# A change to a kernel

A Trainium2 kernel in raw Bass. Each change is traced through the code before it is run; then its result is given, and at the end why.

## The inputs

The reference program's inputs, by name, type and shape:

~~~text
L0_attn_a_x: float32 [16, 256, 128]
L0_attn_a_w_q: float32 [16, 64, 128]
L0_attn_a_w_k: float32 [16, 64, 128]
L0_attn_a_w_v: float32 [16, 64, 128]
L0_attn_a_w_o: float32 [128, 1024]
L0_attn_b_Wq: float32 [128, 1024]
L0_attn_b_Wk: float32 [128, 1024]
L0_attn_b_Wv: float32 [128, 1024]
L0_attn_b_Wpost: float32 [1024, 128]
L0_ffn_Wr: float32 [128, 16]
L0_ffn_Wg: float32 [16, 128, 64]
L0_ffn_Wu: float32 [16, 128, 64]
L0_ffn_Wd: float32 [16, 64, 128]
L0_ffn_Sg: float32 [128, 128]
L0_ffn_Su: float32 [128, 128]
L0_ffn_Sd: float32 [128, 128]
~~~

## The kernel

This version passes the check below. Parts that the changes do not touch are left out, as marked.

~~~python
from contextlib import ExitStack
import concourse.bass as bass
from concourse import mybir
F32 = mybir.dt.float32
F32R = mybir.dt.float32r
BF16 = mybir.dt.bfloat16
I32 = mybir.dt.int32
ALU = mybir.AluOpType
ACT = mybir.ActivationFunctionType
AX = mybir.AxisListType
P = 128
BATCH, SEQ = 16, 256
TILES = SEQ // P
HEADS, DH = 16, 64
PAIRS = HEADS // 2
EXPERTS = 16
EPS = 1e-5
# ... lines 18 to 27 stand in the diff
FPAIRS = EXPERTS // 2
FBLOCKS = FPAIRS + 1
FLAG = 3
MISC_USES = 4
class Unit:
    def __init__(self, it, c, first=False, last=False, end=False):
        self.it, self.c, self.first, self.last, self.end = it, c, first, last, end
        self.par = c % 2
    def count(self, per, plus):
        return self.it * (2 * per) + (per * self.c + plus)
def wait(eng, sem, value):
    if isinstance(value, int) and value <= 0:
        return
    eng.wait_ge(sem, value)
def each_unit(eng, units, body):
    body(Unit(0, 0, first=True))
    with eng.Fori(0, (units - 2) // 2) as it:
        body(Unit(it, 1))
        body(Unit(it, 2))
    body(Unit((units - 2) // 2, 1, last=True))
def attention_stream(first, last):
# ... lines 49 to 82 stand in the diff
        def sb(name, shape, dt=F32):
            return ctx.enter_context(nc.sbuf_tensor(name, shape, dt))
        def sem(name):
            return ctx.enter_context(nc.semaphore(name))
        x = sb("x", [P, BATCH * TILES, P])
        ident = sb("ident", [P, P])
# ... lines 89 to 93 left out
        m_hi = sb("m_hi", [P, HEADS, P], F32R)
        m_lo = sb("m_lo", [P, HEADS, P], F32R)
        v_hi = sb("v_hi", [P, HEADS * DH], F32R)
        v_lo = sb("v_lo", [P, HEADS * DH], F32R)
        o_hi = sb("o_hi", [P, PAIRS, P], F32R)
        o_lo = sb("o_lo", [P, PAIRS, P], F32R)
        raw_b = sb("raw_b", [P, 4, HEADS * DH])
# ... lines 101 to 109 left out
        raw_r = sb("raw_r", [P, EXPERTS])
        xt_hi = sb("xt_hi", [P, 2, FTOK], F32R)
        xt_lo = sb("xt_lo", [P, 2, FTOK], F32R)
# ... lines 113 to 128 stand in the diff
        moments = sb("moments", [P, 3, FTILES])
        var = sb("var", [P, FTILES])
        newton = sb("newton", [P, 3, FTILES])
# ... lines 132 to 135 left out
        values = wide[:, :, :].rearrange("p (s t) n -> p s t n", s=2)
        flat = wide[:, :, :].rearrange("p a n -> p (a n)")
        silu = flat[:, 0:2 * FTOK].rearrange("p (r n) -> p r n", r=2)
        hid = flat[:, 2 * FTOK:5 * FTOK].rearrange("p (r n) -> p r n", r=3)
        fout_s = flat[:, 5 * FTOK:6 * FTOK]
# ... lines 141 to 147 stand in the diff
        loaded_a = sem("loaded_a")
        loaded_b = sem("loaded_b")
# ... lines 150 to 152 left out
        prep_made = sem("prep_made")
        prep_hi = sem("prep_hi")
# ... lines 155 to 162 stand in the diff
        xt_hi_done = sem("xt_hi_done")
        y_hi_done = sem("y_hi_done")
        exp_done = sem("exp_done")
        gelu_done = sem("gelu_done")
# ... lines 167 to 175 stand in the diff
        up_made = sem("up_made")
        spread_made = sem("spread_made")
# ... lines 178 to 186 left out
        gated = sem("gated")
        weighted = sem("weighted")
# ... lines 189 to 228 stand in the diff
        def misc_use(layer, unit, what):
            if unit is None:
                return FL * layer + ("x", "logits", "cw").index(what)
            if unit.end:
                return FL * (layer + 1) - 1
            if unit.first:
                return FL * layer + 3 + ("x", "logits", "cw").index(what)
            order = ("out",) if unit.last else ("x", "logits", "out", "cw")
            return unit.count(MISC_USES, FL * layer + 2 + order.index(what))
# ... lines 238 to 275 left out
        JOBS = [attention_jobs(0), ffn_jobs(), attention_jobs(1)]
        JOB_START = [0, len(JOBS[0]), len(JOBS[0]) + len(JOBS[1])]
        MADE_START = [0, len(JOBS[0]), len(JOBS[0])]
        def prep_pe(eng, stage):
            made = MADE_START[stage]
# ... lines 281 to 294 left out
        def job_source(stage, i):
            work, src, _, hi, _ = JOBS[stage][i]
# ... lines 297 to 301 left out
        def prep_act(eng, stage):
            made = MADE_START[stage]
            for i, (work, _, scale, hi, _) in enumerate(JOBS[stage]):
                if work is not None:
                    made += 1
                    eng.wait_ge(prep_made, made)
                eng.activation(hi, job_source(stage, i), ACT.Copy, scale=scale).then_inc(prep_hi, 1)
        def prep_dve(eng, stage):
            for i, (work, _, scale, hi, lo) in enumerate(JOBS[stage]):
                eng.wait_ge(prep_hi, JOB_START[stage] + i + 1)
                eng.scalar_tensor_tensor(out=lo, in0=job_source(stage, i), scalar=scale, in1=hi.bitcast(F32),
                                         op0=ALU.mult, op1=ALU.subtract).then_inc(prep_lo, 1)
# ... lines 314 to 330 left out
        def _(eng):
# ... lines 332 to 339 left out
            for w, part in enumerate((sg, su, sd)):
                eng.dma_start(raw_f[:, w, FPAIRS, :], part).then_inc(loaded_f, 16)
            eng.dma_start(raw_r[:, :], wr).then_inc(loaded_f, 16)
            for w, part in enumerate((wq_b, wk_b, wv_b)):
                eng.dma_start(raw_b[:, w, :], part).then_inc(loaded_b, 16)
# ... lines 345 to 352 left out
        def _(eng):
            eng.memset(ident[:, :], 0.0).then_inc(consts, 1)
# ... lines 355 to 360 left out
            for m in (ident, ident_b):
# ... lines 362 to 367 left out
            for part in range(3):
                view = select[:, :, :].rearrange("p a (g f) -> p a g f", g=2)
# ... lines 370 to 404 stand in the diff
                        k = unit.count(FBLOCKS, FUNITS * FBLOCKS * layer + f)
                        slot = (unit.par * FBLOCKS + f) % 3
                        eng.wait_ge(hid_hi_done, k + 1)
                        eng.tensor_tensor(hid_lo[:, slot, :], hid[:, slot, :], hid_hi[:, slot, :].bitcast(F32), ALU.subtract)\
# ... lines 409 to 413 left out
            pool_ffn(1)
        @block.scalar
# ... lines 416 to 488 stand in the diff
            def act_ffn(layer):
                def take_fx(unit, slot):
                    eng.wait_ge(misc_made, misc_use(layer, unit, "x") + 1)
                    eng.activation(xt_hi[:, slot, :], misc[:, :], ACT.Copy).then_inc(fxt_hi_done, 1)
                def router(unit):
                    eng.wait_ge(misc_free, misc_use(layer, unit, "logits") + 1)
                    eng.activation(prob_r[:, 1, :, :], prob_r[:, 0, :, :], ACT.Exp).then_inc(router_exp, 1)
                def take_cw(unit, slot):
                    use_no = misc_use(layer, unit, "cw")
                    eng.wait_ge(misc_made, use_no + 1)
                    eng.activation(cw_t[:, slot, :], misc_b[0:3 * EXPERTS, 0:FTOK], ACT.Copy).then_inc(misc_free, 1)
                def silus(unit, f):
                    k = unit.count(FBLOCKS, FUNITS * FBLOCKS * layer + f)
                    slot = (unit.par * FBLOCKS + f) % 2
                    eng.wait_ge(gate_made, k + 1)
                    wait(eng, gated, k - 1)
                    eng.activation(silu[:, slot, :], gate[slot][:, :], ACT.Silu).then_inc(silu_done, 1)
                def high(unit, f):
# ... lines 507 to 510 left out
                    else:
                        eng.wait_ge(weighted, unit.count(FPAIRS, FUNITS * FPAIRS * layer + f) + 1)
                    wait(eng, down_made, k - 2)
                    eng.activation(hid_hi[:, slot, :], hid[:, slot, :], ACT.Copy).then_inc(hid_hi_done, 1)
                def take_fout(unit):
                    slot = 1 - unit.par
                    eng.wait_ge(down_made, unit.count(FBLOCKS, FUNITS * FBLOCKS * layer))
                    eng.activation(fout_s, acc[slot][:, :], ACT.Copy).then_inc(fout_done, 1)
# ... lines 519 to 549 left out
            before_layer(eng, 1)
            act_ffn(1)
# ... lines 552 to 560 stand in the diff
                    eng.matmul(masked, ident_b[:, :], causal[:, :], start=False, stop=False, skip_group_check=True)
# ... lines 562 to 589 stand in the diff
                        q = slice(t * P, (t + 1) * P)
                        diagonal = None if layer else score[h % 2][:, t * SEQ + t * P:t * SEQ + (t + 1) * P]
                        last = three(dst, y_hi[:, h % 2, q], y_lo[:, h % 2, q], xt_hi[:, slot, 0:keys], xt_lo[:, slot, 0:keys],
                                     masked=diagonal)
# ... lines 594 to 662 stand in the diff
                                out(unit, unit.count(PAIRS, BATCH * PAIRS * layer))
# ... lines 664 to 674 stand in the diff
            def ffn(layer):
                def x_t(unit, number):
                    no = misc_use(layer, unit, "x")
                    wait(eng, misc_free, no)
                    eng.wait_ge(fxn_done, number)
                    for t in range(FTILES):
                        last = eng.transpose(misc[:, t * P:(t + 1) * P], xn[:, t, :], ident[:, :])
                    last.then_inc(misc_made, 1)
                def logits(unit, slot):
                    no = misc_use(layer, unit, "logits")
                    eng.wait_ge(misc_free, no)
                    for t in range(FTILES):
                        tok = slice(t * P, (t + 1) * P)
                        last = three(misc[:, t * EXPERTS:(t + 1) * EXPERTS], xt_hi[:, slot, tok], xt_lo[:, slot, tok],
                                     r_hi[:, :], r_lo[:, :])
                    last.then_inc(misc_made, 1)
                def cw_turned(unit, number):
                    no = misc_use(layer, unit, "cw")
                    eng.wait_ge(misc_free, no)
                    eng.wait_ge(cw_done, number)
# ... lines 695 to 698 left out
                def blocks(unit, f):
# ... lines 700 to 702 left out
                    wait(eng, silu_done, k - 1)
                    three(gate[b][:, :], g_hi[:, f, :], g_lo[:, f, :], *xs).then_inc(gate_made, 1)
                    wait(eng, gated, k - 1)
                    three(up[b][:, :], u_hi[:, f, :], u_lo[:, f, :], *xs).then_inc(up_made, 1)
                    if f < FPAIRS:
                        wait(eng, weighted, unit.count(FPAIRS, FUNITS * FPAIRS * layer + f))
# ... lines 709 to 718 left out
                def out_t(unit, number):
                    no = misc_use(layer, unit, "out")
                    eng.wait_ge(misc_free, no)
                    eng.wait_ge(fout_done, number)
# ... lines 723 to 728 left out
                def unit_work(unit):
                    for f in range(FBLOCKS):
                        if f == 0:
                            eng.wait_ge(misc_free, FL * layer + 3 if unit.first else unit.count(MISC_USES, FL * layer + 2))
# ... lines 733 to 765 left out
        def _(eng):
            class Chain:
                def __init__(self):
                    self.base, self.k = 0, 0
                def at(self, value):
# ... lines 771 to 776 left out
            def tiles_of(unit, ahead, tiles):
                if unit is None:
                    return x[:, 0:tiles, :]
                at = unit.count(tiles, ahead * tiles)
                return x[:, at:at + tiles, :] if isinstance(at, int) else x[:, bass.ds(at, tiles), :]
            def normalise(src, tiles, done):
# ... lines 783 to 793 left out
                v, r, a, b = var[:, 0:tiles], newton[:, 0, 0:tiles], newton[:, 1, 0:tiles], newton[:, 2, 0:tiles]
                chain.link(eng.tensor_scalar(v, both, EPS, None, ALU.add))
                chain.link(eng.tensor_scalar(a.bitcast(I32), v.bitcast(I32), 1, None, ALU.logical_shift_right))
                chain.link(eng.tensor_scalar(r.bitcast(I32), a.bitcast(I32), -1.0, float(0x5F3759DF), ALU.mult, ALU.add))
                for _ in range(3):
                    chain.link(eng.scalar_tensor_tensor(out=a, in0=r, scalar=-0.5, in1=r, op0=ALU.mult, op1=ALU.mult))
                    chain.link(eng.tensor_tensor(b, a, v, ALU.mult))
                    chain.link(eng.scalar_tensor_tensor(out=r, in0=b, scalar=1.5, in1=r, op0=ALU.add, op1=ALU.mult))
                for t in range(tiles):
                    last = eng.tensor_scalar(xn[:, t, :], src[:, t, :], mean[:, t:t + 1], r[:, t:t + 1],
                                             ALU.subtract, ALU.mult)
                last.then_inc(done, 1)
            NORM = 16
            def add_normalised(layer, unit, tiles, number):
                if layer:
# ... lines 809 to 874 stand in the diff
                normalise(tiles_of(None, 0, TILES), TILES, xn_done)
                add_normalised(layer, None, tiles_of(None, 0, TILES), BATCH * layer + 1)
# ... lines 877 to 913 stand in the diff
                def low_fx(unit, slot, number):
                    eng.wait_ge(fxt_hi_done, number)
                    eng.tensor_tensor(xt_lo[:, slot, :], misc[:, :], xt_hi[:, slot, :].bitcast(F32), ALU.subtract)\
                       .then_inc(misc_free, 1)
                def shift_logits(unit):
# ... lines 919 to 921 left out
                    eng.tensor_tensor(prob_r[:, 0, :, :], lg, wide_top(0), ALU.subtract).then_inc(misc_free, 1)
                def wide_top(i):
                    return top[:, i, :].unsqueeze(2).to_broadcast([P, FTILES, EXPERTS])
                e, p, key, kept = (prob_r[:, i, :, :] for i in (1, 0, 2, 3))
                def router_softmax(number):
                    eng.wait_ge(router_exp, number)
                    chain.link(eng.tensor_reduce(top[:, 0, :], e, AX.X, ALU.add))
# ... lines 929 to 940 left out
                def router_parts():
# ... lines 942 to 947 left out
                    eng.tensor_tensor(parts[2], kept, parts[1], ALU.subtract).then_inc(cw_done, 1)
                def hidden(unit, f):
# ... lines 950 to 954 left out
                    wait(eng, hid_lo_done, k - 2)
                    eng.tensor_tensor(hid[:, slot, :], up[b][:, :], silu[:, b, :], ALU.mult).then_inc(gated, 1)
                    if f < FPAIRS:
                        eng.wait_ge(spread_made, unit.count(FPAIRS, FUNITS * FPAIRS * layer + f) + 1)
                        eng.wait_ge(gated, k + 1)
                        eng.tensor_tensor(hid[:, slot, :], spread[:, :], hid[:, slot, :], ALU.mult).then_inc(weighted, 1)
# ... lines 961 to 1019 left out
def kernel(**inputs):
# ... lines 1021 to 1026 left out
    for name in _INS:
        a = _np.ascontiguousarray(inputs[name])
        arrays[f"in_{name}"] = a
        args.append(nc.dram_tensor(f"in_{name}", a.shape, _mybir.dt.from_np(a.dtype), kind="ExternalInput").ap())
# ... lines 1031 to 1034 left out
~~~

## The check

Each version is built for the chip and then run in the instruction-level simulator with its race detector on. The run must end, and the outputs must be finite and agree with the reference within bounds. A version can fail by a data race, a semaphore race, a deadlock, NaN or inf, wrong values, a read of memory that it has not written, or a refusal by the build. The simulator fills memory that was never written with NaN and refuses most reads of bytes that still belong to an earlier tile.

## Change 1, to the kernel above

~~~diff
--- before.py
+++ after.py
@@ -18,10 +18,9 @@
 SCALE = 1.0 / 8.0
 NEG = -3.0e38
 V_PARTS = 4
-PROLOGUE_USES = 1 + V_PARTS + 3
-USES = 1 + V_PARTS + HEADS + PAIRS + 2
-LAYER_USES = BATCH * USES
-END_USES = 3
+NEXT_USES = 1 + V_PARTS
+SIDE_USES = NEXT_USES + 2
+Y_AHEAD, S_AHEAD = 4, 3
 FTOK = 512
 FTILES = FTOK // P
 FUNITS = BATCH * SEQ // FTOK
@@ -49,34 +48,26 @@
     out = []
     for h in range(HEADS):
         step = [("probs_t", h)]
-        if h + 3 < HEADS or not last:
-            step.append(("y", h + 3))
-        pair_before = h % 2 == 0 and (h or not first)
-        if pair_before:
-            step.append(("rsum", h // 2 - 1))
-        if h + 2 < HEADS or not last:
-            step.append(("scores", h + 2))
-        if pair_before:
+        if h + Y_AHEAD < HEADS or not last:
+            step.append(("y", h + Y_AHEAD))
+        if h + S_AHEAD < HEADS or not last:
+            step.append(("scores", h + S_AHEAD))
+        if h % 2 == 0 and (h or not first):
             step.append(("av", h // 2 - 1))
-        if not first and h == 12:
+        if not first and h == 13:
             step.append(("out", 0))
-        if not first and h == 14:
+        if not first and h == 15:
             step.append(("out_t", 0))
-        if not last and h == 8:
+        if not last and h == 7:
             step.append(("x_t", 0))
-        if not last and 9 <= h < 9 + V_PARTS:
-            step.append(("v", h - 9))
+        if not last and 8 <= h < 8 + V_PARTS:
+            step.append(("v", h - 8))
         out.append(step)
     return out
-EPILOGUE = [("rsum", -1), ("av", -1), ("out", 0), ("out_t", 0)]
-PROLOGUE = [("x_t", 0)] + [("v", i) for i in range(V_PARTS)] + [("y", 0), ("y", 1), ("scores", 0), ("y", 2), ("scores", 1)]
-BANKED = ("x_t", "v", "y", "rsum", "out", "out_t")
-def use_positions(events):
-    out = {}
-    for e in events:
-        if e[0] in BANKED:
-            out[e] = len(out)
-    return out
+SPLITS = {2: 0, 3: 1, 4: 2, 6: 3, 7: 4, 8: 5, 10: 6, 11: 7}
+PROLOGUE = [("x_t", 0)] + [("v", i) for i in range(V_PARTS)]\
+    + [("y", 0), ("y", 1), ("scores", 0), ("y", 2), ("scores", 1), ("y", 3), ("scores", 2)]
+SIDE = ("x_t", "v", "out", "out_t")
 def build_program(nc, x_in, wq_a, wk_a, wv_a, wo_a, wq_b, wk_b, wv_b, wo_b, wr, wg, wu, wd, sg, su, sd, out):
     ctx = ExitStack()
     with ctx:
@@ -113,16 +104,14 @@
         wide = sb("wide", [P, 4, HEADS * DH])
         y_hi = sb("y_hi", [P, 2, SEQ], F32R)
         y_lo = sb("y_lo", [P, 2, SEQ], F32R)
-        probs = sb("probs", [P, 2, TILES, SEQ])
-        probs_t = sb("probs_t", [P, 4, TILES, SEQ])
+        probs = sb("probs", [P, 4, TILES, SEQ])
+        probs_t = sb("probs_t", [P, 4, TILES * SEQ])
         cat = sb("cat", [P, 2, PAIRS, SEQ])
         cat_hi = sb("cat_hi", [P, PAIRS, SEQ], F32R)
         cat_lo = sb("cat_lo", [P, PAIRS, SEQ], F32R)
-        rsum = sb("rsum", [P, 2, SEQ])
-        sums = sb("sums", [P, 2, HEADS, TILES])
-        negmax = sb("negmax", [P, 2, HEADS, TILES])
-        rec = sb("rec", [P, 2, TILES, 2])
-        rec_wide = sb("rec_wide", [P, 2, TILES, 2, DH])
+        sums = sb("sums", [P, 4, TILES])
+        negmax = sb("negmax", [P, 4, TILES])
+        rec = sb("rec", [P, 4, TILES])
         out_s = sb("out_s", [P, SEQ])
         xn = sb("xn", [P, FTILES, P])
         stats = sb("stats", [P, FTILES, 6])
@@ -141,7 +130,8 @@
         hid_hi = cat_hi[:, :, :].rearrange("p a n -> p (a n)")[:, 0:3 * FTOK].rearrange("p (r n) -> p r n", r=3)
         hid_lo = cat_lo[:, :, :].rearrange("p a n -> p (a n)")[:, 0:3 * FTOK].rearrange("p (r n) -> p r n", r=3)
         banks = [ctx.enter_context(nc.psum_tensor(f"bank{i}", [P, 512], F32)) for i in range(8)]
-        proj, score, turn, heads_out = banks[0:2], banks[2:4], banks[4:6], banks[6:8]
+        proj, score, turn, side = banks[0:2], banks[2:4], banks[4:6], banks[7]
+        heads_out = banks[6]
         gate, up, spread, misc, acc = banks[0:2], banks[2:4], banks[4], banks[5], banks[6:8]
         misc_b = misc[:, :].bitcast(BF16)
         loaded_x = sem("loaded_x")
@@ -155,8 +145,10 @@
         prep_lo = sem("prep_lo")
         prep_turned = sem("prep_turned")
         dve_chain = sem("dve_chain")
-        proj_made = sem("proj_made")
-        proj_free = [sem("proj_free0"), sem("proj_free1")]
+        side_made = sem("side_made")
+        side_free = sem("side_free")
+        y_made = sem("y_made")
+        y_lo_done = sem("y_lo_done")
         score_made = sem("score_made")
         turn_made = sem("turn_made")
         heads_made = sem("heads_made")
@@ -167,9 +159,9 @@
         xn_done = sem("xn_done")
         max_done = sem("max_done")
         turn_done = sem("turn_done")
-        rec_small = sem("rec_small")
         rec_done = sem("rec_done")
-        norm_done = sem("norm_done")
+        scaled = sem("scaled")
+        heads_taken = sem("heads_taken")
         cat_hi_done = sem("cat_hi_done")
         cat_lo_done = sem("cat_lo_done")
         gate_made = sem("gate_made")
@@ -189,40 +181,24 @@
         cw_done = sem("cw_done")
         hid_lo_done = sem("hid_lo_done")
         block = ctx.enter_context(nc.Block())
-        def use(layer, unit, pos):
+        POS = {(f, l): [e for s in attention_stream(f, l) for e in s if e[0] in SIDE]
+               for f, l in ((True, False), (False, False), (False, True))}
+        def side_use(layer, unit, event):
+            start = LAYER_USES * layer
             if unit is None:
-                m, turns = LAYER_USES * layer + pos, 0
-            elif unit.first:
-                m, turns = LAYER_USES * layer + PROLOGUE_USES + pos, 0
-            else:
-                m, turns = LAYER_USES * layer + PROLOGUE_USES - END_USES + USES * unit.c + pos, unit.it * USES
-            return m % 2, m // 2 + turns, m + turns * 2
-        def mark(layer, unit, pos):
-            bank, before, m = use(layer, unit, pos)
-            return bank, before + 1, m + 1
-        POS = {(f, l): use_positions([e for s in attention_stream(f, l) for e in s])
-               for f, l in ((True, False), (False, False), (False, True))}
-        POS_PRO = use_positions(PROLOGUE)
-        POS_EPI = use_positions(EPILOGUE)
-        def pos_of(unit, event):
-            return POS[(unit.first, unit.last)][event]
-        def mark_of(layer, unit, event):
-            if unit is None:
-                return mark(layer, None, POS_PRO[event])
+                return start + PROLOGUE.index(event)
             if unit.end:
-                m = LAYER_USES * (layer + 1) - END_USES + POS_EPI[event]
-                return m % 2, m // 2 + 1, m + 1
-            return mark(layer, unit, pos_of(unit, event))
-        def y_mark(layer, unit, h):
-            if h > 2:
-                return mark_of(layer, unit, ("y", h))
+                return start + LAYER_USES - 2 + (event[0] == "out_t")
+            pos = POS[(unit.first, unit.last)].index(event)
             if unit.first:
-                return mark_of(layer, None, ("y", h))
-            return mark(layer, unit, -1)
+                return start + NEXT_USES + pos
+            return unit.count(SIDE_USES, start + 2 * NEXT_USES - SIDE_USES + pos)
+        LAYER_USES = BATCH * SIDE_USES
         def before_layer(eng, layer):
-            if layer >= 0:
-                bank, frees, _ = mark_of(layer, END, ("out_t", 0))
-                eng.wait_ge(proj_free[bank], frees)
+            eng.wait_ge(side_free, LAYER_USES * (layer + 1))
+        def turned(layer, k, q):
+            at = (k * TILES + q - (0 if layer else k)) * P
+            return slice(at, at + P)
         END = Unit(BATCH // 2, 0, end=True)
         FEND = Unit(FUNITS // 2, 0, end=True)
         FL = FUNITS * MISC_USES
@@ -370,35 +346,47 @@
                 eng.affine_select(out=view, in_=view, compare_op=ALU.not_equal, fill=1.0, base=-EXPERTS * part,
                                   pattern=[[-2, FPAIRS], [-1, 2], [0, DH]], channel_multiplier=1).then_inc(consts, 1)
                 eng.wait_ge(consts, 9 + EXPERTS + part + 1)
+            def scale(layer, unit, h):
+                n = unit.count(HEADS, BATCH * HEADS * layer + h)
+                eng.wait_ge(rec_done, n + 1)
+                if layer:
+                    last = eng.tensor_tensor(probs[:, h % 4, :, :], probs[:, h % 4, :, :],
+                                             rec[:, h % 4, :].unsqueeze(2).to_broadcast([P, TILES, SEQ]), ALU.mult)
+                else:
+                    for t in range(TILES):
+                        part = probs[:, h % 4, t, 0:(t + 1) * P]
+                        last = eng.tensor_tensor(part, part, rec[:, h % 4, t:t + 1].to_broadcast([P, (t + 1) * P]), ALU.mult)
+                last.then_inc(scaled, 1)
             def split(layer, unit, c, wait_out):
                 b = unit.count(PAIRS, BATCH * PAIRS * layer + c - PAIRS)
                 slot = 1 - unit.par
                 if layer == 0:
-                    eng.wait_ge(norm_done, b + 1)
+                    eng.wait_ge(heads_taken, b + 1)
                 else:
                     eng.wait_ge(gelu_done, unit.count(2, -2 + c // 4 + 1))
                 if wait_out is not None:
-                    eng.wait_ge(proj_made, wait_out)
+                    eng.wait_ge(side_made, wait_out)
                 eng.tensor_tensor(cat_hi[:, c, :], cat[:, slot, c, :], zero[:, :].to_broadcast([P, SEQ]), ALU.subtract).then_inc(cat_hi_done, 1)
                 eng.wait_ge(cat_hi_done, b + 1)
                 eng.tensor_tensor(cat_lo[:, c, :], cat[:, slot, c, :], cat_hi[:, c, :].bitcast(F32), ALU.subtract)\
                    .then_inc(cat_lo_done, 1)
             def pool_attention(layer):
+                for h in range(S_AHEAD - 1):
+                    scale(layer, Unit(0, 0), h)
                 def unit_work(unit):
-                    for p in range(PAIRS):
-                        if not unit.first and 1 <= p <= 4:
-                            for c in (2 * p - 2, 2 * p - 1):
-                                out_before = None
-                                if c == 0:
-                                    pos = POS[(False, False)][("out", 0)] - USES
-                                    out_before = mark(layer, unit, pos)[2]
-                                    if isinstance(unit.it, int) and 2 * unit.it + unit.c < 2:
-                                        out_before = None
-                                split(layer, unit, c, out_before)
+                    for h in range(HEADS):
+                        if h + S_AHEAD - 1 < HEADS or not unit.last:
+                            scale(layer, unit, h + S_AHEAD - 1)
+                        if not unit.first and h in SPLITS:
+                            c = SPLITS[h]
+                            out_before = None
+                            if c == 0 and not (isinstance(unit.it, int) and 2 * unit.it + unit.c < 2):
+                                out_before = side_use(layer, unit, ("out", 0)) - SIDE_USES + 1
+                            split(layer, unit, c, out_before)
                 each_unit(eng, BATCH, unit_work)
+                last = Unit(BATCH // 2 - 1, 1, last=True)
                 for c in range(PAIRS):
-                    last = Unit(BATCH // 2 - 1, 1, last=True)
-                    split(layer, END, c, mark_of(layer, last, ("out", 0))[2] if c == 0 else None)
+                    split(layer, END, c, side_use(layer, last, ("out", 0)) + 1 if c == 0 else None)
             def pool_ffn(layer):
                 def unit_work(unit):
                     for f in range(FBLOCKS):
@@ -416,73 +404,69 @@
         def _(eng):
             eng.dma_start(raw_a[:, 2, :].rearrange("p (j d) -> p j d", d=P), wv_a.rearrange("(j g) v d -> (g v) j d", g=2)).then_inc(loaded_a, 16)
             eng.dma_start(raw_a[:, 3, :], wo_a).then_inc(loaded_a, 16)
-            def take_x(layer, unit, number, xt_slot):
-                bank, _, made = mark_of(layer, unit, ("x_t", 0))
-                eng.wait_ge(proj_made, made)
-                eng.activation(xt_hi[:, xt_slot, 0:SEQ], proj[bank][:, 0:SEQ], ACT.Copy).then_inc(xt_hi_done, 1)
+            def take_x(layer, unit, slot):
+                eng.wait_ge(side_made, side_use(layer, unit, ("x_t", 0)) + 1)
+                eng.activation(xt_hi[:, slot, 0:SEQ], side[:, 0:SEQ], ACT.Copy).then_inc(xt_hi_done, 1)
             def take_v(layer, unit, i, slot):
-                bank, _, made = mark_of(layer, unit, ("v", i))
-                eng.wait_ge(proj_made, made)
-                eng.activation(values[:, slot, i // 2, (i % 2) * 512:(i % 2 + 1) * 512], proj[bank][:, :], ACT.Copy)\
-                   .then_inc(proj_free[bank], 1)
+                eng.wait_ge(side_made, side_use(layer, unit, ("v", i)) + 1)
+                eng.activation(values[:, slot, i // 2, (i % 2) * 512:(i % 2 + 1) * 512], side[:, :], ACT.Copy)\
+                   .then_inc(side_free, 1)
             def take_y(layer, unit, h):
-                bank, _, made = mark_of(layer, unit, ("y", h))
-                eng.wait_ge(proj_made, made)
-                eng.activation(y_hi[:, h % 2, :], proj[bank][:, 0:SEQ], ACT.Copy).then_inc(y_hi_done, 1)
+                n = unit.count(HEADS, BATCH * HEADS * layer + h)
+                eng.wait_ge(y_made, n + 1)
+                eng.activation(y_hi[:, h % 2, :], proj[h % 2][:, 0:SEQ], ACT.Copy).then_inc(y_hi_done, 1)
             def exps(layer, unit, h):
                 n = unit.count(HEADS, BATCH * HEADS * layer + h)
-                slot = (unit.par + h // HEADS) % 2
-                hh = h % HEADS
                 eng.wait_ge(max_done, n + 1)
                 for t in range(TILES):
                     keys = SEQ if layer else (t + 1) * P
-                    last = eng.activation(probs[:, h % 2, t, 0:keys], score[h % 2][:, t * SEQ:t * SEQ + keys], ACT.Exp,
-                                          bias=negmax[:, slot, hh, t:t + 1], accum_out=sums[:, slot, hh, t:t + 1])
+                    last = eng.activation(probs[:, h % 4, t, 0:keys], score[h % 2][:, t * SEQ:t * SEQ + keys], ACT.Exp,
+                                          bias=negmax[:, h % 4, t:t + 1], accum_out=sums[:, h % 4, t:t + 1])
                 last.then_inc(exp_done, 1)
-            def take_rsum(layer, unit, p):
-                bank, _, made = mark_of(layer, unit, ("rsum", p))
-                eng.wait_ge(proj_made, made)
-                wait(eng, norm_done, unit.count(PAIRS, BATCH * PAIRS * layer + p - 1))
-                eng.activation(rsum[:, p % 2, :], proj[bank][:, 0:SEQ], ACT.Copy).then_inc(proj_free[bank], 1)
+            def take_heads(layer, unit, p):
+                eng.wait_ge(heads_made, unit.count(PAIRS, BATCH * PAIRS * layer + p) + 1)
+                if p == 0:
+                    wait(eng, cat_lo_done, unit.count(PAIRS, BATCH * PAIRS * layer - PAIRS))
+                slot = unit.par if p >= 0 else 1 - unit.par
+                eng.activation(cat[:, slot, p % PAIRS, :], heads_out[:, 0:SEQ], ACT.Copy).then_inc(heads_taken, 1)
             def gelu(unit):
                 slot = 1 - unit.par
-                eng.wait_ge(norm_done, unit.count(PAIRS, BATCH * PAIRS))
+                eng.wait_ge(heads_taken, unit.count(PAIRS, BATCH * PAIRS))
                 for half in range(2):
                     part = cat[:, slot, 4 * half:4 * half + 4, :]
                     eng.activation(part, part, ACT.Gelu).then_inc(gelu_done, 1)
             def take_out(layer, unit):
-                bank, _, made = mark_of(layer, unit, ("out", 0))
-                eng.wait_ge(proj_made, made)
-                eng.activation(out_s[:, :], proj[bank][:, 0:SEQ], ACT.Copy).then_inc(proj_free[bank], 1)
+                eng.wait_ge(side_made, side_use(layer, unit, ("out", 0)) + 1)
+                eng.activation(out_s[:, :], side[:, 0:SEQ], ACT.Copy).then_inc(side_free, 1)
             def act_attention(layer):
                 start = Unit(0, 0, first=True)
-                take_x(layer, None, 0, 0)
-                take_v(layer, None, 0, 0)
-                take_v(layer, None, 2, 0)
-                take_y(layer, None, 0)
-                take_y(layer, None, 1)
-                exps(layer, start, 0)
-                take_y(layer, None, 2)
-                exps(layer, start, 1)
+                take_x(layer, None, 0)
+                for i in range(0, V_PARTS, 2):
+                    take_v(layer, None, i, 0)
+                for e, i in PROLOGUE:
+                    if e == "y":
+                        take_y(layer, start, i)
+                    elif e == "scores":
+                        exps(layer, start, i)
                 def unit_work(unit):
                     for h, step in enumerate(attention_stream(unit.first, unit.last)):
-                        if ("y", h + 3) in step:
-                            take_y(layer, unit, h + 3)
-                        if ("rsum", h // 2 - 1) in step:
-                            take_rsum(layer, unit, h // 2 - 1)
-                        if ("scores", h + 2) in step:
-                            exps(layer, unit, h + 2)
+                        if ("y", h + Y_AHEAD) in step:
+                            take_y(layer, unit, h + Y_AHEAD)
+                        if ("scores", h + S_AHEAD) in step:
+                            exps(layer, unit, h + S_AHEAD)
+                        if ("av", h // 2 - 1) in step:
+                            take_heads(layer, unit, h // 2 - 1)
                         if layer and not unit.first and h == 1:
                             gelu(unit)
                         if ("out", 0) in step:
                             take_out(layer, unit)
                         if ("x_t", 0) in step:
-                            take_x(layer, unit, 1, 1 - unit.par)
-                        for i in (0, 2):
+                            take_x(layer, unit, 1 - unit.par)
+                        for i in range(V_PARTS):
                             if ("v", i) in step:
                                 take_v(layer, unit, i, 1 - unit.par)
                 each_unit(eng, BATCH, unit_work)
-                take_rsum(layer, END, -1)
+                take_heads(layer, END, -1)
                 if layer:
                     gelu(END)
                 take_out(layer, END)
@@ -552,9 +536,7 @@
         @block.tensor
         def _(eng):
             def claim(layer, unit, event):
-                bank, frees, _ = mark_of(layer, unit, event)
-                wait(eng, proj_free[bank], frees - 1)
-                return proj[bank]
+                wait(eng, side_free, side_use(layer, unit, event))
             def three(dst, a_hi, a_lo, b_hi, b_lo, start=True, stop=True, masked=None):
                 eng.matmul(dst, a_hi, b_hi, start=start, stop=False)
                 if masked is not None:
@@ -562,28 +544,29 @@
                 eng.matmul(dst, a_hi, b_lo, start=False, stop=False)
                 return eng.matmul(dst, a_lo, b_hi, start=False, stop=stop)
             def attention(layer):
-                def x_t(unit, slot, number):
-                    bank = claim(layer, unit, ("x_t", 0))
+                def x_t(unit, number):
+                    claim(layer, unit, ("x_t", 0))
                     eng.wait_ge(xn_done, number)
                     for t in range(TILES):
-                        last = eng.transpose(bank[:, t * P:(t + 1) * P], xn[:, t, :], ident[:, :])
-                    last.then_inc(proj_made, 1)
+                        last = eng.transpose(side[:, t * P:(t + 1) * P], xn[:, t, :], ident[:, :])
+                    last.then_inc(side_made, 1)
                 def v(unit, i, slot):
-                    bank = claim(layer, unit, ("v", i))
-                    if i == 0:
-                        b, frees, _ = mark_of(layer, unit, ("x_t", 0))
-                        eng.wait_ge(proj_free[b], frees)
+                    claim(layer, unit, ("v", i))
                     tok = slice((i // 2) * P, (i // 2 + 1) * P)
                     cols = slice((i % 2) * 512, (i % 2 + 1) * 512)
-                    three(bank[:, :], xt_hi[:, slot, tok], xt_lo[:, slot, tok], v_hi[:, cols], v_lo[:, cols])\
-                        .then_inc(proj_made, 1)
-                def y(unit, h, slot):
-                    bank = claim(layer, unit, ("y", h))
-                    three(bank[:, 0:SEQ], m_hi[:, h % HEADS, :], m_lo[:, h % HEADS, :],
-                          xt_hi[:, slot, 0:SEQ], xt_lo[:, slot, 0:SEQ]).then_inc(proj_made, 1)
-                def scores(mark_y, h, slot):
-                    b, frees, _ = mark_y
-                    eng.wait_ge(proj_free[b], frees)
+                    three(side[:, :], xt_hi[:, slot, tok], xt_lo[:, slot, tok], v_hi[:, cols], v_lo[:, cols])\
+                        .then_inc(side_made, 1)
+                def y(unit, h):
+                    n = unit.count(HEADS, BATCH * HEADS * layer + h)
+                    slot = (unit.par + h // HEADS) % 2
+                    wait(eng, y_lo_done, n - 1)
+                    three(proj[h % 2][:, 0:SEQ], m_hi[:, h % HEADS, :], m_lo[:, h % HEADS, :],
+                          xt_hi[:, slot, 0:SEQ], xt_lo[:, slot, 0:SEQ]).then_inc(y_made, 1)
+                def scores(unit, h):
+                    n = unit.count(HEADS, BATCH * HEADS * layer + h)
+                    slot = (unit.par + h // HEADS) % 2
+                    eng.wait_ge(y_lo_done, n + 1)
+                    wait(eng, exp_done, n - 1)
                     for t in range(TILES):
                         keys = SEQ if layer else (t + 1) * P
                         dst = score[h % 2][:, t * SEQ:t * SEQ + keys]
@@ -594,69 +577,58 @@
                     last.then_inc(score_made, 1)
                 def probs_turned(unit, h):
                     n = unit.count(HEADS, BATCH * HEADS * layer + h)
-                    eng.wait_ge(exp_done, n + 1)
+                    eng.wait_ge(scaled, n + 1)
                     wait(eng, turn_done, n - 1)
                     for k in range(TILES):
                         for q in range(TILES):
                             if layer or k <= q:
-                                last = eng.transpose(turn[h % 2][:, k * SEQ + q * P:k * SEQ + (q + 1) * P],
-                                                     probs[:, h % 2, q, k * P:(k + 1) * P], ident[:, :])
+                                last = eng.transpose(turn[h % 2][:, turned(layer, k, q)],
+                                                     probs[:, h % 4, q, k * P:(k + 1) * P], ident[:, :])
                     last.then_inc(turn_made, 1)
-                def rsums(unit, p):
-                    g = unit.count(PAIRS, BATCH * PAIRS * layer + p)
-                    bank = claim(layer, unit, ("rsum", p))
-                    eng.wait_ge(rec_done, g + 1)
-                    for t in range(TILES):
-                        last = eng.transpose(bank[:, t * P:(t + 1) * P],
-                                             rec_wide[:, p % 2, t, :, :].rearrange("p a n -> p (a n)"), ident[:, :])
-                    last.then_inc(proj_made, 1)
                 def av(unit, p):
+                    wait(eng, heads_taken, unit.count(PAIRS, BATCH * PAIRS * layer + p))
                     eng.wait_ge(turn_done, unit.count(HEADS, BATCH * HEADS * layer + 2 * p + 2))
                     slot = unit.par if p >= 0 else 1 - unit.par
                     for k in range(TILES):
                         q0 = 0 if layer else k * P
                         for g in range(2):
                             h = (2 * p + g) % HEADS
-                            last = eng.matmul(heads_out[p % 2][DH * g:DH * g + DH, q0:SEQ],
+                            last = eng.matmul(heads_out[DH * g:DH * g + DH, q0:SEQ],
                                               values[:, slot, k, h * DH:(h + 1) * DH],
-                                              probs_t[:, h % 4, k, q0:SEQ], start=(k == 0), stop=(k == TILES - 1),
+                                              probs_t[:, h % 4, turned(layer, k, q0 // P).start:turned(layer, k, TILES - 1).stop], start=(k == 0), stop=(k == TILES - 1),
                                               skip_group_check=True)
                     last.then_inc(heads_made, 1)
                 def out(unit, b):
-                    bank = claim(layer, unit, ("out", 0))
+                    claim(layer, unit, ("out", 0))
                     eng.wait_ge(cat_lo_done, b)
                     for j in range(PAIRS):
-                        last = three(bank[:, 0:SEQ], o_hi[:, j, :], o_lo[:, j, :], cat_hi[:, j, :], cat_lo[:, j, :],
+                        last = three(side[:, 0:SEQ], o_hi[:, j, :], o_lo[:, j, :], cat_hi[:, j, :], cat_lo[:, j, :],
                                      start=(j == 0), stop=(j == PAIRS - 1))
-                    last.then_inc(proj_made, 1)
+                    last.then_inc(side_made, 1)
                 def out_t(unit):
-                    bank = claim(layer, unit, ("out_t", 0))
-                    b, frees, _ = mark_of(layer, unit, ("out", 0))
-                    eng.wait_ge(proj_free[b], frees)
+                    claim(layer, unit, ("out_t", 0))
                     for t in range(TILES):
-                        last = eng.transpose(bank[:, t * P:(t + 1) * P], out_s[:, t * P:(t + 1) * P], ident[:, :])
-                    last.then_inc(proj_made, 1)
+                        last = eng.transpose(side[:, t * P:(t + 1) * P], out_s[:, t * P:(t + 1) * P], ident[:, :])
+                    last.then_inc(side_made, 1)
                 start = Unit(0, 0, first=True)
                 for e, i in PROLOGUE:
                     if e == "x_t":
-                        x_t(None, 0, BATCH * layer + 1)
+                        x_t(None, BATCH * layer + 1)
                     elif e == "v":
                         v(None, i, 0)
                     elif e == "y":
-                        y(None, i, 0)
+                        y(start, i)
                     else:
-                        scores(mark_of(layer, None, ("y", i)), i, 0)
+                        scores(start, i)
                 def unit_work(unit):
                     for step in attention_stream(unit.first, unit.last):
                         for e, i in step:
                             if e == "probs_t":
                                 probs_turned(unit, i)
                             elif e == "y":
-                                y(unit, i, (unit.par + i // HEADS) % 2)
+                                y(unit, i)
                             elif e == "scores":
-                                scores(y_mark(layer, unit, i), i, (unit.par + i // HEADS) % 2)
-                            elif e == "rsum":
-                                rsums(unit, i)
+                                scores(unit, i)
                             elif e == "av":
                                 av(unit, i)
                             elif e == "out":
@@ -664,11 +636,10 @@
                             elif e == "out_t":
                                 out_t(unit)
                             elif e == "x_t":
-                                x_t(unit, 1 - unit.par, unit.count(1, BATCH * layer + 2))
+                                x_t(unit, unit.count(1, BATCH * layer + 2))
                             else:
                                 v(unit, i, 1 - unit.par)
                 each_unit(eng, BATCH, unit_work)
-                rsums(END, -1)
                 av(END, -1)
                 out(END, BATCH * PAIRS * (layer + 1))
                 out_t(END)
@@ -809,66 +780,41 @@
                     eng.wait_ge(xn_done, number)
                     chain.link(eng.tensor_tensor(tiles, tiles, xn[:, 0:TILES, :], ALU.add))
             def low_x(layer, unit, slot, number):
-                bank, _, made = mark_of(layer, unit, ("x_t", 0))
                 eng.wait_ge(xt_hi_done, number)
-                eng.tensor_tensor(xt_lo[:, slot, 0:SEQ], proj[bank][:, 0:SEQ], xt_hi[:, slot, 0:SEQ].bitcast(F32),
-                                  ALU.subtract).then_inc(proj_free[bank], 1)
+                eng.tensor_tensor(xt_lo[:, slot, 0:SEQ], side[:, 0:SEQ], xt_hi[:, slot, 0:SEQ].bitcast(F32),
+                                  ALU.subtract).then_inc(side_free, 1)
             def take_v(layer, unit, i, slot):
-                bank, _, made = mark_of(layer, unit, ("v", i))
-                eng.wait_ge(proj_made, made)
-                eng.tensor_copy(values[:, slot, i // 2, (i % 2) * 512:(i % 2 + 1) * 512], proj[bank][:, :])\
-                   .then_inc(proj_free[bank], 1)
+                eng.wait_ge(side_made, side_use(layer, unit, ("v", i)) + 1)
+                eng.tensor_copy(values[:, slot, i // 2, (i % 2) * 512:(i % 2 + 1) * 512], side[:, :])\
+                   .then_inc(side_free, 1)
             def low_y(layer, unit, h):
-                n = (unit or Unit(0, 0)).count(HEADS, BATCH * HEADS * layer + h)
-                bank, _, _ = mark_of(layer, unit, ("y", h))
+                n = unit.count(HEADS, BATCH * HEADS * layer + h)
                 eng.wait_ge(y_hi_done, n + 1)
-                eng.tensor_tensor(y_lo[:, h % 2, :], proj[bank][:, 0:SEQ], y_hi[:, h % 2, :].bitcast(F32),
-                                  ALU.subtract).then_inc(proj_free[bank], 1)
+                eng.tensor_tensor(y_lo[:, h % 2, :], proj[h % 2][:, 0:SEQ], y_hi[:, h % 2, :].bitcast(F32),
+                                  ALU.subtract).then_inc(y_lo_done, 1)
             def maxima(layer, unit, h):
                 n = unit.count(HEADS, BATCH * HEADS * layer + h)
-                slot = (unit.par + h // HEADS) % 2
-                hh = h % HEADS
                 eng.wait_ge(score_made, n + 1)
                 if layer:
-                    last = eng.tensor_reduce(negmax[:, slot, hh, :], score[h % 2][:, :].rearrange("p (t k) -> p t k", t=TILES),
+                    last = eng.tensor_reduce(negmax[:, h % 4, :], score[h % 2][:, :].rearrange("p (t k) -> p t k", t=TILES),
                                              AX.X, ALU.max, negate=True)
                 else:
                     for t in range(TILES):
-                        last = eng.tensor_reduce(negmax[:, slot, hh, t:t + 1], score[h % 2][:, t * SEQ:t * SEQ + (t + 1) * P],
+                        last = eng.tensor_reduce(negmax[:, h % 4, t:t + 1], score[h % 2][:, t * SEQ:t * SEQ + (t + 1) * P],
                                                  AX.X, ALU.max, negate=True)
                 last.then_inc(max_done, 1)
-            def reciprocals(layer, unit, p):
-                eng.wait_ge(exp_done, unit.count(HEADS, BATCH * HEADS * layer + 2 * p + 2))
-                g = unit.count(PAIRS, BATCH * PAIRS * layer + p)
-                eng.reciprocal(rec[:, p % 2, :, :], sums[:, unit.par, 2 * p:2 * p + 2, :].rearrange("p h t -> p t h"))\
-                   .then_inc(rec_small, 1)
-                eng.wait_ge(rec_small, g + 1)
-                eng.tensor_copy(rec_wide[:, p % 2, :, :, :], rec[:, p % 2, :, :].unsqueeze(3).to_broadcast([P, TILES, 2, DH]))\
-                   .then_inc(rec_done, 1)
+            def reciprocals(layer, unit, h):
+                eng.wait_ge(exp_done, unit.count(HEADS, BATCH * HEADS * layer + h) + 1)
+                eng.reciprocal(rec[:, h % 4, :], sums[:, h % 4, :]).then_inc(rec_done, 1)
             def take_probs(layer, unit, h):
                 n = unit.count(HEADS, BATCH * HEADS * layer + h)
                 eng.wait_ge(turn_made, n + 1)
-                if layer:
-                    last = eng.tensor_copy(probs_t[:, h % 4, :, :].rearrange("p t k -> p (t k)"), turn[h % 2][:, :])
-                else:
-                    eng.tensor_copy(probs_t[:, h % 4, 0, :], turn[h % 2][:, 0:SEQ])
-                    last = eng.tensor_copy(probs_t[:, h % 4, 1, P:SEQ], turn[h % 2][:, SEQ + P:2 * SEQ])
-                last.then_inc(turn_done, 1)
-            def norm(layer, unit, p):
-                g = unit.count(PAIRS, BATCH * PAIRS * layer + p)
-                bank, frees, _ = mark_of(layer, unit, ("rsum", p))
-                eng.wait_ge(proj_free[bank], frees)
-                eng.wait_ge(heads_made, g + 1)
-                if p == 0:
-                    wait(eng, cat_lo_done, unit.count(PAIRS, BATCH * PAIRS * layer - PAIRS))
-                slot = unit.par if p >= 0 else 1 - unit.par
-                eng.tensor_tensor(cat[:, slot, p % PAIRS, :], heads_out[p % 2][:, 0:SEQ], rsum[:, p % 2, :], ALU.mult)\
-                   .then_inc(norm_done, 1)
+                cols = turned(layer, TILES - 1, TILES - 1).stop
+                eng.tensor_copy(probs_t[:, h % 4, 0:cols], turn[h % 2][:, 0:cols]).then_inc(turn_done, 1)
             def add_out(layer, unit, tiles):
-                bank, _, made = mark_of(layer, unit, ("out_t", 0))
-                eng.wait_ge(proj_made, made)
-                eng.tensor_tensor(tiles, tiles, proj[bank][:, 0:SEQ].rearrange("p (t d) -> p t d", t=TILES), ALU.add)\
-                   .then_inc(proj_free[bank], 1)
+                eng.wait_ge(side_made, side_use(layer, unit, ("out_t", 0)) + 1)
+                eng.tensor_tensor(tiles, tiles, side[:, 0:SEQ].rearrange("p (t d) -> p t d", t=TILES), ALU.add)\
+                   .then_inc(side_free, 1)
             def dve_attention(layer, links):
                 start = Unit(0, 0, first=True)
                 chain.at(links)
@@ -877,37 +823,33 @@
                 per = NORM + layer
                 assert chain.k == per
                 low_x(layer, None, 0, BATCH * layer + 1)
-                take_v(layer, None, 1, 0)
-                take_v(layer, None, 3, 0)
-                low_y(layer, None, 0)
-                low_y(layer, None, 1)
-                maxima(layer, start, 0)
-                low_y(layer, None, 2)
-                maxima(layer, start, 1)
+                for i in range(1, V_PARTS, 2):
+                    take_v(layer, None, i, 0)
+                for e, i in PROLOGUE:
+                    if e == "y":
+                        low_y(layer, start, i)
+                    elif e == "scores":
+                        maxima(layer, start, i)
+                        if i:
+                            reciprocals(layer, start, i - 1)
                 def unit_work(unit):
                     for h, step in enumerate(attention_stream(unit.first, unit.last)):
-                        if h % 2:
-                            reciprocals(layer, unit, h // 2)
                         take_probs(layer, unit, h)
-                        if ("y", h + 3) in step:
-                            low_y(layer, unit, h + 3)
-                        if ("scores", h + 2) in step:
-                            maxima(layer, unit, h + 2)
-                        if ("av", h // 2 - 1) in step:
-                            norm(layer, unit, h // 2 - 1)
-                        if h == 6 and not unit.last:
+                        if ("y", h + Y_AHEAD) in step:
+                            low_y(layer, unit, h + Y_AHEAD)
+                        if h + S_AHEAD - 1 < HEADS or not unit.last:
+                            reciprocals(layer, unit, h + S_AHEAD - 1)
+                        if ("scores", h + S_AHEAD) in step:
+                            maxima(layer, unit, h + S_AHEAD)
+                        if h == 5 and not unit.last:
                             chain.at(unit.count(per, links + per))
                             normalise(tiles_of(unit, 1, TILES), TILES, xn_done)
                             add_normalised(layer, unit, tiles_of(unit, 1, TILES), unit.count(1, BATCH * layer + 2))
                         if ("x_t", 0) in step:
                             low_x(layer, unit, 1 - unit.par, unit.count(1, BATCH * layer + 2))
-                        for i in (1, 3):
-                            if ("v", i) in step:
-                                take_v(layer, unit, i, 1 - unit.par)
                         if ("out_t", 0) in step:
                             add_out(layer, unit, tiles_of(unit, -1, TILES))
                 each_unit(eng, BATCH, unit_work)
-                norm(layer, END, -1)
                 add_out(layer, END, x[:, (BATCH - 1) * TILES:BATCH * TILES, :])
                 return links + per * BATCH
             def dve_ffn(layer, links):
~~~

### Trace

1. Hunks in order.
- Constants: `NEXT_USES` 5, `SIDE_USES` 7, `Y_AHEAD` 4, `S_AHEAD` 3.
- `attention_stream`: y and scores further ahead, rsum gone, x_t at h=7, v at 8..11, out 13, out_t 15; `SPLITS`, longer `PROLOGUE`.
- SBUF: `probs`, `sums`, `negmax`, `rec` get 4 slots; `rsum`, `rec_wide` go.
- PSUM: `side` = bank 7, `heads_out` = bank 6 alone.
- Semaphores: `side_made`, `side_free`, `y_made`, `y_lo_done`, `scaled`, `heads_taken` replace `proj_made`, `proj_free`, `rec_small`, `norm_done`.
- `side_use`, `before_layer`, `turned`.
- Pool: new `scale`; `split` waits.
- ScalarE: `take_heads` replaces `take_rsum`; all four v parts in the loop.
- TensorE: `claim`, `y`, `scores`, `probs_turned`, `av`.
- VectorE: `reciprocals` per head, one-copy `take_probs`, `norm` removed.

2. Side-use counts. Per layer: prologue 5, first unit 5, 14 middle units × 7, last 2, END 2 = 112 = `LAYER_USES`. First unit: positions 5..9. Sequence 1: 7·1 + (10 − 7 + pos) = 10..16. Sequence 15: 7·14 + 7 + 3 + pos = 108, 109. END: 110, 111. Contiguous. Each use has one free: `low_x`, `take_v`, `take_out`, `add_out`. In the prologue ScalarE frees parts 0, 2 and VectorE parts 1, 3; in the loop ScalarE frees all.

3. Can different increments meet `side_free`? `claim` for use m waits `side_free >= m`, and the free of use m needs `side_made >= m + 1`, so increments form a chain. `claim` of v 0 waits for `low_x`, and `claim` of out_t for `take_out`, which replaces the removed extra waits. The dropped guard `if layer >= 0` matters only for a call with −1, which would become `wait_ge(side_free, 0)`; the callers are mostly left out.

4. `y` bank and `y_hi`/`y_lo`. y(n) waits `y_lo_done >= n - 1`, meaning `low_y(n-2)`, which follows `take_y(n-2)`; `proj[h % 2]` is free. Does `take_y(n)` overwrite `y_hi[:, n % 2]` under scores(n−2)? At step h TensorE issues y(h+4); scores(h+2) was issued at step h−1. In the prologue y2 follows scores 0, y3 follows scores 1, y4 follows scores 2. The Trainium skill, TensorE: Matmul & The Clock Gate, states that matmuls start and end in program order, so `y_made >= n + 1` covers it.

5. Score banks. scores(n) waits `exp_done >= n - 1`: exps(n−2) is done, and it waited on maxima(n−2). Both readers of `score[h % 2]` are closed by that line.

6. Slot reuse modulo 4. exps(n), at step n−3, writes `probs[n % 4]` and `sums`. probs_t(n−4) was issued at step n−4, ahead of scores(n) on TensorE, and exps(n) waits `max_done`, which waits `score_made`. probs_t(n−4) waited `scaled >= n - 3`, which waited `rec_done`, so the reads of `sums` and `rec` for n−4 are done. `reciprocals(n)` waits `exp_done >= n + 1`, inheriting that chain. maxima(n) over `negmax`: scores(n) waited on exps(n−2), later than exps(n−4).

7. Counts of `rec_done` and `scaled`. Prologue: heads 0, 1 on both engines; the loop does h+2; the last unit stops at head 15. Total 256 per layer. In `scale`, GpSimd reads and writes SBUF only; the two layer-0 instructions touch different t. Layer 0 reads columns `0:(t + 1) * P`, exactly those exps wrote.

8. `turned`. Layer 0: (0,0) → 0..128, (0,1) → 128..256, (1,1) → 256..384; `cols` = 384, all written. `av` k=0 reads 0..256, k=1 reads 256..384 against output columns 128..256. Layer 1: 0..512. Widths match.

9. `probs_t[h % 4]` reuse. `take_probs(4)` follows probs_t(4), issued after av(0) at step 2. For odd heads: `take_probs(5)` overwrites head 1, read by av(0) too. `take_probs(6)` overwrites head 2, read by av(1) at step 4. Matmul order plus `turn_made` closes each.

10. Single `heads_out` bank. av(g) waits `heads_taken >= g`, so `take_heads(g-1)` has read bank 6. At h=0, p=−1 gives g = 8s − 1; the first unit has p = 0..6; END gives g = 127 and waits `turn_done >= 256`. The two heads write partitions 0..63 and 64..127, separate quadrants, and `start=(k == 0)` covers all columns. `take_heads` over `cat[slot]`: for sequence s, p=0 waits `cat_lo_done >= 8s - 8`, the splits of sequence s−2, the former holder. `gelu` waits `heads_taken >= 128 + 8s`, met by the take at step 0.

11. `xt` and `values` slots. y(16) comes at step 12, after x_t at 7; v 0 at step 8 waited `low_x`. The last reader of the old xt slot is scores(15) at step 12 of the previous unit, earlier on TensorE. `values` slot 1−par was last read by av(−1) at step 0, before v at step 8; `take_v` waits `side_made`. `take_out` over `out_s`: out's `claim` follows the earlier out_t on TensorE.

12. Is there a cycle at a step? TensorE: probs_t(h) needs scale(h), made at Pool step h−2 from exps(h) at step h−3. y(h+4) needs `low_y(h+2)` from step h−2. scores(h+3) needs `low_y(h+3)` from step h−1. av needs `take_probs(h-1)` from step h−1. VectorE's reciprocals(h+2) needs exps from step h−1. x_t at 7 needs normalise at VectorE step 5. out at 13 needs split 7 at Pool step 11, which needs only earlier takes or `gelu` at step 1. Split 0 at Pool step 2 waits for out of the previous unit: 10 + 5 + 7 − 7 + 1 = 16 for sequence 2, right. `unit.c < 2` exempts no loop unit; for sequence 1 the value is 15 − 7 + 1 = 9, prologue or first-unit v, met early. Pool step 2 in layer 1 waits on `gelu` at ScalarE step 1, which follows take_heads(−1) at step 0, needing av(−1) and `take_probs(15)`: all earlier. Prologue: v 1 needs ScalarE, v 2 VectorE, in chained order. Every wait points backward.

13. `xn` reuse: normalise at step 5 overwrites `xn` read by the previous x_t; `low_x` on VectorE waited `xt_hi_done` earlier, and its waits in lines 783 to 793 are left out. `add_out` at 15 touches tiles of the previous sequence, normalise the next.

14. Space per partition: `probs` grows 4096 B; `rsum` 2048, `rec_wide` 2048 and about 450 B of statistics go. Net shrink. Semaphores: six added, five removed.

15. Values: probabilities are normalised before the transpose, instead of after av; the result is the same up to rounding.

16. Weighing. No fault follows from the printed lines. The riskiest new access is exps rewriting `probs[:, h % 4]` and `sums`, closed by `eng.wait_ge(scaled, n + 1)` in `probs_turned` through `score_made` and `max_done`; next is the single bank 6, closed by `wait(eng, heads_taken, ...)`. The layer transitions are partly left out. The version is expected to pass.

Verdict before the run: it passes the check (chance of passing: 72 in 100).

### Result

The version passed the check.

## Why change 1 passed

A near version failed with a data race:

~~~text
PsumBankConflict: PSUM bank conflict (core 0): PE WRITE(bank6) and the earlier Activation READ(bank6) both use PSUM bank 6, partitions 0-31, and nothing orders them: the earlier instruction is Activation instruction #996 and engine PE is only synchronized with Activation instructions through #993.
Prior Instruction I-1762 : ACT Activation wait:S[heads_made]>=126 out=[dt.float32@cat_set+3328:[[4096, 128], [1, 256]]] in=[dt.float32@bank6_set+256:[[512, 128], [1, 256]], 0, 1, 0] func=ActivationFunctionType.Copy  update:S[heads_taken]++1
[cut]
~~~

From that version to this one:

~~~diff
--- before.py
+++ after.py
@@ -132,5 +132,5 @@
         banks = [ctx.enter_context(nc.psum_tensor(f"bank{i}", [P, 512], F32)) for i in range(8)]
         proj, score, turn, side = banks[0:2], banks[2:4], banks[4:6], banks[7]
-        heads_out = [banks[6][:, 0:SEQ], banks[6][:, SEQ:2 * SEQ]]
+        heads_out = banks[6]
         gate, up, spread, misc, acc = banks[0:2], banks[2:4], banks[4], banks[5], banks[6:8]
         misc_b = misc[:, :].bitcast(BF16)
@@ -429,5 +429,5 @@
                     wait(eng, cat_lo_done, unit.count(PAIRS, BATCH * PAIRS * layer - PAIRS))
                 slot = unit.par if p >= 0 else 1 - unit.par
-                eng.activation(cat[:, slot, p % PAIRS, :], heads_out[p % 2], ACT.Copy).then_inc(heads_taken, 1)
+                eng.activation(cat[:, slot, p % PAIRS, :], heads_out[:, 0:SEQ], ACT.Copy).then_inc(heads_taken, 1)
             def gelu(unit):
                 slot = 1 - unit.par
@@ -587,5 +587,5 @@
                     last.then_inc(turn_made, 1)
                 def av(unit, p):
-                    wait(eng, heads_taken, unit.count(PAIRS, BATCH * PAIRS * layer + p - 1))
+                    wait(eng, heads_taken, unit.count(PAIRS, BATCH * PAIRS * layer + p))
                     eng.wait_ge(turn_done, unit.count(HEADS, BATCH * HEADS * layer + 2 * p + 2))
                     slot = unit.par if p >= 0 else 1 - unit.par
@@ -594,5 +594,5 @@
                         for g in range(2):
                             h = (2 * p + g) % HEADS
-                            last = eng.matmul(heads_out[p % 2][DH * g:DH * g + DH, q0:SEQ],
+                            last = eng.matmul(heads_out[DH * g:DH * g + DH, q0:SEQ],
                                               values[:, slot, k, h * DH:(h + 1) * DH],
                                               probs_t[:, h % 4, turned(layer, k, q0 // P).start:turned(layer, k, TILES - 1).stop], start=(k == 0), stop=(k == TILES - 1),
~~~

The single `heads_out` bank is the place the near version broke. In `av`, the wait on `heads_taken` for `unit.count(PAIRS, BATCH * PAIRS * layer + p)` holds av(g) until `take_heads` of pair g−1 has read bank 6.

The near version split bank 6 into column halves and waited for `p - 1`, which covers only pair g−2. The Trainium skill, PSUM — Partial Sum Buffer, states that two engines collide on one bank and quadrant even at different addresses; the message agrees.

I-1762 waits `heads_made>=126`, so g = 125. It reads `bank6_set+256` and writes `cat_set+3328` = 2048 + 5·256: slot 1, pair 5, the last sequence of layer 0. The writer is not named; it is likely av(126), which waited only for `heads_taken >= 125`.

Earlier pairs were likely covered by a side chain: the `scores` issued just before `av` waits on `y_lo_done`, behind a `take_y` that ScalarE issues after the previous `take_heads`. The last unit has no `scores` at h = 14, so that cover is gone.

The passing version makes the order explicit: av(126) waits for 126, the increment of that read. Behaviour on the chip: not run.

The trace in hindsight. Step 10 decided the risk that the near version exposes: "av(g) waits `heads_taken >= g`" is right. Step 16 ranked it second, behind the reuse of `probs[:, h % 4]`, which step 6 closes correctly. The counts of step 2 (112, 10..16, 108 and 109), step 12 (16 and 9) and step 14 (4096 against 2048 + 2048 + 448) recompute. Steps 3 and 13 rested partly on left-out lines: the callers of `before_layer` and the waits inside `normalise`. The pass settles those doubts and the layer transitions for the simulator only.

To carry over. When two PSUM buffers are folded into one bank, check that each TensorE write waits for the previous read of that bank and quadrant, whichever columns it used. Count this in the last unit too, where look-ahead work that ordered it indirectly is dropped.
